# A change to a kernel

A Trainium2 kernel in raw Bass. Each change is traced through the code before it is run; then its result is given, and at the end why.

## The inputs

The reference program's inputs, by name, type and shape:

~~~text
L0_attn_a_resid: float32 [4, 1024, 256]
L0_attn_a_norm_w: float32 [256]
L0_attn_a_skip_w: float32 [512, 256]
L0_attn_a_in_w: float32 [512, 256]
L0_attn_a_conv_w: float32 [512, 4]
L0_attn_a_conv_b: float32 [512]
L0_attn_a_wd1: float32 [128, 512]
L0_attn_a_wd2: float32 [512, 128]
L0_attn_a_wd2_b: float32 [512]
L0_attn_a_wB: float32 [16, 512]
L0_attn_a_wC: float32 [16, 512]
L0_attn_a_A_log: float32 [512, 16]
L0_attn_a_W_D: float32 [512]
L0_attn_a_out_w: float32 [256, 512]
L0_attn_b_Wq: float32 [256, 256]
L0_attn_b_Wk: float32 [256, 256]
L0_attn_b_Wv: float32 [256, 256]
L0_attn_b_Wu: float32 [256, 256]
L0_attn_b_Wo: float32 [256, 256]
L0_ffn_W_q: float32 [256, 128]
L0_ffn_keys: float32 [2, 64, 64]
L0_ffn_down_embed: float32 [512, 256]
L0_ffn_up_embed: float32 [512, 256]
L0_ffn_gate_w: float32 [256, 1024]
L0_ffn_up_w: float32 [256, 1024]
L0_ffn_down_w: float32 [1024, 256]
~~~

## The kernel

This version passes the check below. Parts that the changes do not touch are left out, as marked.

~~~python
from contextlib import ExitStack
import numpy as np
import concourse.bass as bass
from concourse import mybir
FP32 = mybir.dt.float32
FP32R = mybir.dt.float32r
BF16 = mybir.dt.bfloat16
ALU = mybir.AluOpType
ACT = mybir.ActivationFunctionType
AX = mybir.AxisListType
P = 128
BATCH, SEQ, D = 4, 1024, 256
TOKENS = BATCH * SEQ
CHUNK = 512
CHUNKS = TOKENS // CHUNK
TILES = CHUNK // P
KD = D // P
E, N, R, TAPS = 512, 16, 128, 4
KE = E // P
EPS = 1e-5
EXP_LN_SET = "natural_log_exp_and_others"
# ... lines 22 to 25 left out
class Chain:
    def __init__(self, eng, sem):
        self.eng, self.sem, self.base, self.k = eng, sem, 0, 0
    def link(self, ins):
        self.k += 1
        ins.then_inc(self.sem, 1)
        self.eng.wait_ge(self.sem, self.base + self.k)
    def enter(self, i, steps):
        self.outer, self.steps = self.base + self.k, steps
        self.base, self.k = self.outer + i * steps, 0
    def leave(self, times):
        assert self.k == self.steps, f"{self.k} links in the loop's body"
        self.base, self.k = self.outer + times * self.steps, 0
def in_time(ap):
    return ap.rearrange("x (b p h) -> x b h p", b=2, h=2)
# ... lines 41 to 44 left out
def mamba(nc, res, dram, shared, norms):
# ... lines 46 to 48 left out
    with ctx:
        def sb(name, shape, dt=FP32):
            return ctx.enter_context(nc.sbuf_tensor("m_" + name, shape, dt))
        def sem(name):
            return ctx.enter_context(nc.semaphore("m_" + name))
        def ps(name, shape):
            return ctx.enter_context(nc.psum_tensor("m_" + name, shape, FP32))
        early = shared.high[:, 1, :].rearrange("p (m d e) -> p m d e", m=2, d=KD)
# ... lines 57 to 69 left out
        ident = shared.ident
# ... lines 71 to 73 left out
        mhalf = sb("mhalf", [P, 2, TILES])
        nothing = sb("nothing", [P, KE, TAPS - 1])
        pause = sb("pause", [P, 2])
        stats = sb("stats", [P, TILES, 6])
        mv = sb("mv", [P, 2, TILES, 2])
# ... lines 79 to 89 left out
        gate = [blocks(shared.even[:, 1, :]), sb("gate", [P, TILES, E])[:, :, :]]
# ... lines 91 to 120 left out
        dve_own, act_own, pool_own = sem("dve_own"), sem("act_own"), sem("pool_own")
# ... lines 122 to 192 left out
        FETCH, PARTS = SECOND_LAST + C_RING, PIECES * KE
# ... lines 194 to 830 left out
        self.turned = sb("turned", [P, KE * TAPS * P + KE * (TAPS - 1 + CHUNK)])
# ... lines 832 to 834 left out
        self.zs = nc.alloc_sbuf_tensor_at("zs", [P, 2, KD, CHUNK], FP32R, offset=at_z)
        self.late = sb("late", [P, KD * P + 2 * 2 * KEYS])
        self.ident = sb("ident", [P, P])
        self.wq = self.late[:, 0:KD * P].rearrange("p (k w) -> p k w", k=KD)
        self.keyz = self.late[:, KD * P:].rearrange("p (t h k) -> p t h k", t=2, h=2)
        self.QT = self.turned[:, 0:CHUNKS * CHUNK].rearrange("p (c t) -> p c t", c=CHUNKS)
class Between:
    def __init__(self, nc, sb):
        at = nc.sbuf_base
        self.SW = sb("SW", [P, 2, TILES * TOP * KEYS])
        self.z = nc.alloc_sbuf_tensor_at("z_att", [P, 2, KD, SEQ], FP32R, offset=at)
        self.zn = sb("zns", [P, 2, TILES, D])
class Norms:
    def __init__(self, sb):
        self.mv = sb("mv", [P, CHUNKS * TILES, 2])
        self.var = sb("var", [P, CHUNKS * TILES])
        self.inv = sb("inv", [P, CHUNKS * TILES, 1])
def token_statistics(nc, own, norms, res, stats, mv4, pause, c):
    for j in range(TILES):
        last = nc.vector.bn_stats(stats[:, j, :], res[:, TILES * c + j, :])
    own.link(last)
    nc.vector.memset(pause[:, 0:1], 0.0)
    for j in range(TILES):
# ... lines 858 to 866 stand in the diff
            return ctx.enter_context(nc.sbuf_tensor(f"{name}_{what}", shape, dt))
        def sem(what):
            return ctx.enter_context(nc.semaphore(f"{name}_{what}"))
        def ps(what, shape):
            return ctx.enter_context(nc.psum_tensor(f"{name}_{what}", shape, FP32))
# ... lines 872 to 878 stand in the diff
        qs = sb("qs", [P, 2, CHUNK // 2])
# ... lines 880 to 885 left out
        S, W = (between.SW[:, i, :].rearrange("p (j a b) -> p j a b", j=TILES, a=TOP) for i in range(2))
        zq = W[:, 0:2, :, :].rearrange("p j a b -> p (j a b)").rearrange("p (j d) -> p j d", j=TILES)
        zT = W[:, 2:4, :, :].rearrange("p j a b -> p (j a b)").rearrange("p (k t) -> p k t", k=KD)
        csum = sb("csum", [P, TILES])
        sil = sb("sil", [P, 2, CHUNK])
        prod = between.zn[:, 1, :, :].rearrange("p j d -> p (j d)").rearrange("p (i t) -> p i t", i=2)
        H = [sb("H_hi", [P, KM, CHUNK], FP32R), sb("H_lo", [P, KM, CHUNK], FP32R)]
        psG, psU, psX, psO = (ps(s, [P, 2, CHUNK]) for s in ("psG", "psU", "psX", "psO"))
        zn_ready, turn_full, zhi_ready, z_ready = sem("zn_ready"), sem("turn_full"), sem("zhi_ready"), sem("z_ready")
        zq_ready, turnq_full, zT_ready = sem("zq_ready"), sem("turnq_full"), sem("zT_ready")
        q_full, QT_ready = sem("q_full"), sem("QT_ready")
        var_ready, inv_ready = sem("var_ready"), sem("inv_ready")
# ... lines 898 to 902 left out
        out_full, out_free = sem("out_full"), sem("out_free")
        dve_own, pool_own = sem("dve_own"), sem("pool_own")
        w_low = sem("w_low") if first else None
        SPREAD = [P, TILES, TOP, KEYS]
        next_zn_half = between.zn[:, 1, :, :]
        def tile(t):
            return Rt[:, :, t, :, :]
        stored = sem("stored")
        if first:
            ws_whole, ws_high, next_var, next_inv = sem("ws_whole"), sem("ws_high"), sem("next_var"), sem("next_inv")
            next_zn, next_turned, next_high = sem("next_zn"), sem("next_turned"), sem("next_high")
        block = ctx.enter_context(nc.Block())
        if first:
# ... lines 916 to 931 left out
        def _(pool):
            own = Chain(pool, pool_own)
            def inverse(k, count):
                at = slice(TILES * k, TILES * (k + 1))
                pool.wait_ge(var_ready, count)
                pool.tensor_tensor(norms.inv[:, at, 0], norms.var[:, at], mhalf[:, 0:TILES], ALU.pow).then_inc(inv_ready, 1)
            def chunk(c, n=None, meanwhile=None):
                pool.wait_ge(Rt_ready, c + 1)
                for b in range(2):
                    pool.tensor_tensor(S[:, 2 * b:2 * b + 2, :, :],
# ... lines 942 to 948 stand in the diff
                pool.tensor_tensor(W[:, :, :, :], ex[:, :, 0:TOP].unsqueeze(3).to_broadcast(SPREAD),
                                   ex[:, :, TOP:TOP + KEYS].unsqueeze(2).to_broadcast(SPREAD),
                                   ALU.mult).then_inc(SW_ready, 1)
            def low(i):
                for part in range(KE):
                    at = slice(CHUNK * part, CHUNK * (part + 1))
# ... lines 955 to 958 left out
            if first:
# ... lines 960 to 968 left out
                with pool.Fori(3, 5) as c:
                    chunk(c, c - 1)
                with pool.Fori(5, CHUNKS) as c:
# ... lines 972 to 982 stand in the diff
        @block.tensor
        def _(pe):
# ... lines 985 to 993 left out
            def turned(out, x):
                for k in range(KD):
                    for j in range(TILES):
                        last = nc.tensor.transpose(out[:, k, j * P:(j + 1) * P], x[:, j, k * P:(k + 1) * P], ident[:, :])
                return last
            def asked(out, x):
                for k in range(KD):
                    last = nc.tensor.matmul(out, wq[:, k, :], x[:, k, :], start=k == 0, stop=k == KD - 1)
                return last
# ... lines 1003 to 1009 stand in the diff
                    return [((slice(None), m, k, slice(None)), (slice(None), k, slice(None))) for k in range(KD)]
                pe.wait_ge(g_free, KM * c + i + 1)
                split_mm(psG[:, i % 2, :], upper, z, column(2 * i if i < KH else KH + i)).then_inc(g_full, 1)
# ... lines 1013 to 1023 left out
            def chunk(c, more, n=None):
                pe.wait_ge(z_ready, c + 1)
                start = first and isinstance(c, int) and c == 0
                for i in range(KM):
# ... lines 1028 to 1030 left out
                    if i == 0:
                        pe.wait_ge(qs_ready, c + 1)
                        for b in range(2):
                            for t in range(2):
                                last = nc.tensor.matmul(psX[:, 0, (2 * b + t) * P:(2 * b + t + 1) * P],
                                                        qs[:, t, b * P:(b + 1) * P],
                                                        keyz[:, t, :, :].rearrange("p h k -> p (h k)"),
# ... lines 1038 to 1048 stand in the diff
                for i in range(2):
                    pe.wait_ge(out_free, 2 * c + i + 1)
                    for h in range(2):
# ... lines 1052 to 1058 left out
                        if first and not more and j < 2:
                            pe.wait_ge(next_zn, j + 1)
                            turned((psX, psG)[j], (zn, next_zn_half)[j]).then_inc(next_turned, 1)
# ... lines 1062 to 1064 left out
            if first:
                chunk(0, True)
                with pe.Fori(1, 5) as c:
                    chunk(c, True, c - 1)
# ... lines 1069 to 1083 stand in the diff
            chunk(CHUNKS - 1, False)
        @block.scalar
        def _(act):
            pairs = QT[:, :, :].rearrange("x (t s) (u w) -> x t (s u) w", t=2, u=2)
            def prepare(c, asked):
                if asked is not None:
                    act.wait_ge(QT_ready, asked)
                nc.scalar.activation(qs[:, :, :], pairs[:, :, c, :], ACT.Copy).then_inc(qs_ready, 1)
# ... lines 1092 to 1094 left out
            def keep(k, ps):
                nc.scalar.activation(in_time(QT[:, k, :]), ps.rearrange("x (b h p) -> x b h p", b=2, h=2),
                                     ACT.Copy).then_inc(QT_ready, 1)
# ... lines 1098 to 1100 left out
            def chunk(c, more, n=None, k=None):
                for i in range(KM):
                    act.wait_ge(g_full, KM * c + i + 1)
                    act.wait_ge(u_free, KM * c + i + 1)
                    nc.scalar.activation(sil[:, i % 2, :], psG[:, i % 2, :], ACT.Silu).then_inc(g_free, 1)
                    if i > 0:
                        high(c, i - 1)
                    if i == 0:
                        act.wait_ge(route_full, c + 1)
# ... lines 1110 to 1122 stand in the diff
                        whole = shared.turned[:, 2 * KD * 2 * D:2 * KD * 4 * D].rearrange("p (k w) -> p k w", k=KD)
                        nc.scalar.activation(shared.ws[:, 0, :, :], whole, ACT.Copy).then_inc(ws_high, 1)
                high(c, KM - 1)
                if first and not more:
                    for half, ps in enumerate((psX, psG)):
                        act.wait_ge(next_turned, half + 1)
# ... lines 1129 to 1135 stand in the diff
                chunk(0, True)
                with act.Fori(0, 2) as b:
                    chunk(2 * b + 1, True, 2 * b, b + 2)
                    chunk(2 * b + 2, True, 2 * b + 1, b + 6)
# ... lines 1140 to 1154 stand in the diff
                chunk(6, True)
            chunk(CHUNKS - 1, False)
        @block.vector
        def _(dve):
            own = Chain(dve, dve_own)
            nc.vector.memset(pause[:, 1:2], 0.0).then_inc(g_free, 2)
            nc.vector.memset(pause[:, 2:3], 0.0).then_inc(u_free, 2)
            nc.vector.memset(pause[:, 3:4], 0.0).then_inc(out_free, 2)
            nc.vector.memset(pause[:, 4:5], 0.0).then_inc(lo_ready, 2)
            def normalise(to, c):
                for j in range(TILES):
                    i = TILES * c + j
                    last = nc.vector.tensor_scalar(to[:, j, :], res[:, i, :], norms.mv[:, i, 0:1],
                                                   norms.inv[:, i, 0:1], ALU.subtract, ALU.mult)
                return last
            def statistics(k):
                own.link(token_statistics(nc, own, norms, res, stats, mv4, pause, k))
# ... lines 1172 to 1184 stand in the diff
                dve.wait_ge(Rt_ready, c + 1)
                nc.vector.memset(pause[:, 0:1], 0.0)
# ... lines 1187 to 1211 left out
            def coefficients(c):
# ... lines 1213 to 1221 left out
                nc.vector.tensor_scalar(edge, edge, 1.0, None, ALU.add).then_inc(C_ready, 1)
            def product(c, i):
# ... lines 1224 to 1226 left out
                nc.vector.tensor_tensor(prod[:, i % 2, :], psU[:, i % 2, :], sil[:, i % 2, :],
                                        ALU.mult).then_inc(u_free, 1)
            def low(c, i):
# ... lines 1230 to 1236 stand in the diff
                        low(c, i - 1)
                    if i == 0:
# ... lines 1239 to 1244 stand in the diff
                        nc.vector.tensor_scalar(norms.var[:, 0:SEQ_TILES], norms.mv[:, 0:SEQ_TILES, 1], EPS, None,
                                                ALU.add).then_inc(next_var, 1)
                    if i == KH + 1 and more:
                        normalise(zn, c + 1).then_inc(zn_ready, 1)
# ... lines 1249 to 1251 left out
                if first and not more:
# ... lines 1253 to 1261 left out
                    for half, ps in enumerate((psX, psG)):
                        dve.wait_ge(next_high, half + 1)
                        at = slice(half * CHUNK, (half + 1) * CHUNK)
                        nc.vector.tensor_tensor(between.z[:, 1, :, at], ps[:, :, :],
                                                between.z[:, 0, :, at].bitcast(FP32), ALU.subtract)
                for i in range(2):
                    dve.wait_ge(out_full, 2 * c + i + 1)
                    x = res[:, :, :].rearrange("p (s h) d -> p s (h d)", h=2)[:, 2 * c + i, :]
# ... lines 1270 to 1281 stand in the diff
                    question(2, 0, 1)
                def start_third():
# ... lines 1284 to 1292 left out
                chunk(4, True)
                with dve.Fori(5, CHUNKS - 1) as c:
                    own.enter(c - 5, 9)
# ... lines 1296 to 1315 stand in the diff
HEADS, HD = 16, 16
SEQ_TILES = SEQ // P
Q_SCALE = 0.25
def attention(nc, res, dram, norms, shared, between):
    ctx = ExitStack()
    with ctx:
        def sb(what, shape, dt=FP32):
            return ctx.enter_context(nc.sbuf_tensor("a_" + what, shape, dt))
        def sem(what):
            return ctx.enter_context(nc.semaphore("a_" + what))
# ... lines 1326 to 1328 left out
        KV_COLUMNS, Q_COLUMNS, U_COLUMNS = 0, 2 * D, 3 * D
        wo = sb("wo", [P, KD, D])
        ident = shared.ident
        same_head = sb("same_head", [P, P])
        mhalf = sb("mhalf", [P, TILES, HEADS])
        pause = sb("pause", [P, 6])
        stats = sb("stats", [P, TILES, 6])
        mv4 = sb("mv4", [P, TILES, 2])
        zn = between.zn[:, :, :, :].rearrange("p h j d -> p (h j) d")
        z = [between.z[:, part, :, :] for part in range(2)]
        kv = sb("kv", [P, SEQ_TILES, 2 * D])
        qT = shared.z[:, :, :, :].rearrange("p a k t -> p (a k t)").rearrange("p (k t) -> p k t", k=KD)
        kvh = sb("kvh", [P, KD, P])
        square = sb("square", [P, SEQ_TILES, D])
# ... lines 1343 to 1348 stand in the diff
        acc = ps("acc", [P, 2, CHUNK])
        ou = ps("ou", [P, TILES, 2 * D])
        w_o, const_ready = sem("w_o"), sem("const_ready")
        turn_full, z_high, z_low = sem("turn_full"), sem("z_high"), sem("z_low")
        var_ready, inv_ready, zn_ready = sem("var_ready"), sem("inv_ready"), sem("zn_ready")
        ring_full, ring_free = sem("ring_full"), sem("ring_free")
        acc_full, kvh_ready, ou_full, ou_free = sem("acc_full"), sem("kvh_ready"), sem("ou_full"), sem("ou_free")
# ... lines 1356 to 1362 stand in the diff
        assert FIRST_Q == KV + SEQ_TILES
        def start(b):
            return FIRST + JOBS * b
# ... lines 1366 to 1370 left out
        def _(pool):
# ... lines 1372 to 1377 left out
            pool.affine_select(out=blocks, in_=blocks, compare_op=ALU.is_ge, fill=0.0, base=HD - 1,
                               pattern=[[HD, P // HD], [0, HD]], channel_multiplier=-1).then_inc(const_ready, 1)
            def inverse_norms(b):
                for h in range(HALVES):
# ... lines 1382 to 1394 stand in the diff
                terms = [(a[i], b[j]) for a, b in terms for i, j in ((0, 0), (0, 1), (1, 0))]
                for n, (a, b) in enumerate(terms):
                    last = nc.tensor.matmul(out, a, b, start=n == 0, stop=n == len(terms) - 1)
# ... lines 1398 to 1433 stand in the diff
                    for g in range(KD):
                        i = KD * half + g
                        pe.wait_ge(ring_free, first + i - 1)
                        at = Q_COLUMNS + g * P
                        split_mm(ring[:, i % 2, :], [([m[:, k, at:at + P] for m in w],
                                                      [x[:, k, half * CHUNK:(half + 1) * CHUNK] for x in z])
                                                     for k in range(KD)]).then_inc(ring_full, 1)
            def heads_out(b, half):
                for t in range(TILES * half, TILES * (half + 1)):
                    j = t % TILES
                    pe.wait_ge(ou_free, SEQ_TILES * b + t + 1)
                    split_mm(ou[:, j, D:], [([x[:, k, t * P:(t + 1) * P] for x in z],
                                             [m[:, k, U_COLUMNS:U_COLUMNS + D] for m in w]) for k in range(KD)])
                    if t == 0:
                        pe.wait_ge(ring_free, start(b))
                        pe.wait_ge(kvh_ready, b + 1)
                    for g in range(KD):
# ... lines 1451 to 1466 stand in the diff
                    for h in range(2):
                        for g in range(KD):
                            last = nc.tensor.matmul(acc[:, i, h * D:(h + 1) * D],
# ... lines 1470 to 1475 stand in the diff
            with pe.Fori(0, BATCH - 1) as b:
# ... lines 1477 to 1497 stand in the diff
                    act.wait_ge(ring_full, first + j + 1)
                    nc.scalar.activation(kv[:, j, 0:D], ring[:, j % 2, 0:D], ACT.Relu, scale=Q_SCALE)
                    nc.scalar.activation(kv[:, j, D:], ring[:, j % 2, D:], ACT.Copy).then_inc(ring_free, 1)
            def queries(first):
                for half in range(HALVES):
                    for g in range(KD):
                        i = KD * half + g
                        act.wait_ge(ring_full, first + i + 1)
                        nc.scalar.activation(qT[:, g, half * CHUNK:(half + 1) * CHUNK], ring[:, i % 2, :], ACT.Relu,
                                             scale=Q_SCALE).then_inc(ring_free, 1)
            def heads_out(b, half):
                for t in range(TILES * half, TILES * (half + 1)):
                    act.wait_ge(ou_full, SEQ_TILES * b + t + 1)
                    nc.scalar.activation(square[:, t, :], ou[:, t % TILES, 0:D], ACT.Square).then_inc(square_ready, 1)
                    nc.scalar.activation(su[:, t, :], ou[:, t % TILES, D:], ACT.Silu).then_inc(su_ready, 1)
            def back(first):
                for i in range(2):
                    act.wait_ge(ring_full, first + i + 1)
                    nc.scalar.activation(ogT[:, 2 * i:2 * i + 2, :].rearrange("p h d -> p (h d)"), ring[:, i, :],
                                         ACT.Copy).then_inc(ring_free, 1)
            keys_values(KV)
            queries(FIRST_Q)
            with act.Fori(0, BATCH - 1) as b:
# ... lines 1521 to 1523 left out
                keys_values(start(b) + KV)
                back(start(b) + BACK[0])
                queries(start(b) + Q)
# ... lines 1527 to 1534 stand in the diff
            nc.vector.memset(pause[:, 2:3], 0.0).then_inc(out_free, 2)
            nc.vector.memset(pause[:, 3:4], 0.0).then_inc(ou_free, TILES)
            def normalise(n):
                dve.wait_ge(inv_ready, n)
                for half in range(HALVES):
                    for j in range(TILES * half, TILES * (half + 1)):
                        i = SEQ_TILES * n + j
                        last = nc.vector.tensor_scalar(zn[:, j, :], res[:, i, :], norms.mv[:, i, 0:1],
                                                       norms.inv[:, i, 0:1], ALU.subtract, ALU.mult)
                    last.then_inc(zn_ready, 1)
            def low_z(n, half):
# ... lines 1546 to 1616 stand in the diff
            return ctx.enter_context(nc.sbuf_tensor(name, shape, dt))
        res = sb("res", [P, TOKENS // P, D])
        shared, norms = Shared(nc, sb), Norms(sb)
# ... lines 1620 to 1666 left out
~~~

## The check

Each version is built for the chip and then run in the instruction-level simulator with its race detector on. The run must end, and the outputs must be finite and agree with the reference within bounds. A version can fail by a data race, a semaphore race, a deadlock, NaN or inf, wrong values, a read of memory that it has not written, or a refusal by the build. The simulator fills memory that was never written with NaN and refuses most reads of bytes that still belong to an earlier tile.

## Change 1, to the kernel above

~~~diff
--- before.py
+++ after.py
@@ -858,9 +858,9 @@
         last = nc.vector.bn_aggr(mv4[:, j, :], stats[:, j, :])
     own.link(last)
     return nc.vector.tensor_copy(norms.mv[:, :, :].rearrange("p (c j) v -> p c j v", j=TILES)[:, c, :, :], mv4[:, :, :])
+ASKED_FIRST, LATE_TILES = (CHUNKS // 2, 0), slice(TILES * 5, TILES * CHUNKS)
 def ffn(nc, res, dram, name, shared, between, norms, first, out=None):
     ASKED = {1: 2, 2: 6, 3: 3, 4: 7} if first else {0: 1, 1: 5, 2: 2, 3: 6, 4: 3, 5: 7}
-    Q0, Z0 = (0, 0) if first else (2, 1)
     ctx = ExitStack()
     with ctx:
         def sb(what, shape, dt=FP32):
@@ -872,7 +872,7 @@
         keyz, ident, wq, QT = shared.keyz, shared.ident, shared.wq, shared.QT
         z = [shared.zs[:, part, :, :] for part in range(2)]
         pause = sb("pause", [P, 5])
-        mhalf = sb("mhalf", [P, SEQ_TILES])
+        mhalf = sb("mhalf", [P, 3 * TILES])
         stats = sb("stats", [P, TILES, 6])
         mv4 = sb("mv4", [P, TILES, 2])
         zn = between.zn[:, 0, :, :]
@@ -942,7 +942,7 @@
                                        Rt[:, b, 0, :, 0:TOP].unsqueeze(3).to_broadcast([P, 2, TOP, KEYS]),
                                        Rt[:, b, 1, :, :].unsqueeze(2).to_broadcast([P, 2, TOP, KEYS]), ALU.add)
                 if n is not None:
-                    pool.wait_ge(q_full, Q0 + n + 1)
+                    pool.wait_ge(q_full, n + 1)
                 if meanwhile is not None:
                     meanwhile(2)
                 pool.wait_ge(ex_ready, c + 1)
@@ -972,11 +972,14 @@
                     chunk(c)
                 pool.wait_ge(next_var, 1)
                 at = slice(0, SEQ_TILES)
-                pool.tensor_tensor(norms.inv[:, at, 0], norms.var[:, at], mhalf[:, :], ALU.pow).then_inc(next_inv, 1)
+                pool.tensor_tensor(norms.inv[:, at, 0], norms.var[:, at], mhalf[:, 0:SEQ_TILES],
+                                   ALU.pow).then_inc(next_inv, 1)
             else:
-                for k in (0, 4, 1, 5, 2, 6, 3, 7):
-                    inverse(k, 1)
-                with pool.Fori(0, 6) as c:
+                chunk(0, 0)
+                pool.wait_ge(var_ready, 1)
+                pool.tensor_tensor(norms.inv[:, LATE_TILES, 0], norms.var[:, LATE_TILES], mhalf[:, :],
+                                   ALU.pow).then_inc(inv_ready, 1)
+                with pool.Fori(1, 6) as c:
                     chunk(c, c)
                 with pool.Fori(6, CHUNKS) as c:
                     chunk(c)
@@ -1003,7 +1006,7 @@
             def turn(c, n):
                 pe.wait_ge(zn_ready, c)
                 if n is not None:
-                    pe.wait_ge(QT_ready, Q0 + n + 1)
+                    pe.wait_ge(QT_ready, n + 1)
                 turned(psX, zn).then_inc(turn_full, 1)
             def hidden(c, i):
                 def column(m):
@@ -1038,11 +1041,11 @@
                                                         start=True, stop=True)
                         last.then_inc(route_full, 1)
                     if i == 1 and n is not None:
-                        pe.wait_ge(zq_ready, Q0 + n + 1)
+                        pe.wait_ge(zq_ready, n + 1)
                         pe.wait_ge(Rt_ready, c + 1)
                         turned(psX, zq).then_inc(turnq_full, 1)
                     if i == 3 and n is not None:
-                        pe.wait_ge(zT_ready, Q0 + n + 1)
+                        pe.wait_ge(zT_ready, n + 1)
                         asked(psX[:, 0, :], zT).then_inc(q_full, 1)
                 if start:
                     pe.wait_ge(w_low, 3)
@@ -1069,15 +1072,6 @@
                 with pe.Fori(5, CHUNKS - 1) as c:
                     chunk(c, True)
             else:
-                pe.wait_ge(zq_ready, 1)
-                turned(psX, zn).then_inc(turnq_full, 1)
-                pe.wait_ge(zq_ready, 2)
-                turned(psU, zq).then_inc(turnq_full, 1)
-                pe.wait_ge(zT_ready, 1)
-                asked(psG[:, 0, :], zT).then_inc(q_full, 1)
-                pe.wait_ge(zT_ready, 2)
-                asked(psG[:, 1, :], prod).then_inc(q_full, 1)
-                pe.wait_ge(QT_ready, 2)
                 with pe.Fori(0, 6) as c:
                     chunk(c, True, c)
                 chunk(6, True)
@@ -1110,13 +1104,13 @@
                         nc.scalar.activation(Rt[:, :, :, :, :].rearrange("p b t h k -> p (b t h k)"), psX[:, 0, :],
                                              ACT.Copy).then_inc(Rt_ready, 1)
                     if i == 2 and k is not None:
-                        act.wait_ge(turnq_full, Q0 + n + 1)
+                        act.wait_ge(turnq_full, n + 1)
                         nc.scalar.activation(zT, psX[:, :, :], ACT.Copy).then_inc(zT_ready, 1)
                     if i == 3:
                         act.wait_ge(dif_ready, c + 1)
                         nc.scalar.activation(ex[:, :, :], ex[:, :, :], ACT.Exp).then_inc(exp_ready, 1)
                     if i == 4 and k is not None:
-                        act.wait_ge(q_full, Q0 + n + 1)
+                        act.wait_ge(q_full, n + 1)
                         keep(k, psX[:, 0, :])
                     if i == 6 and first and not more:
                         act.wait_ge(ws_whole, 16)
@@ -1129,7 +1123,7 @@
                         nc.scalar.activation(between.z[:, 0, :, half * CHUNK:(half + 1) * CHUNK], ps[:, :, :],
                                              ACT.Copy).then_inc(next_high, 1)
                 if more:
-                    prepare(c + 1, None if k is None else Q0 + n + 1)
+                    prepare(c + 1, None if k is None else n + 1)
                     high_z(c + 1)
             if first:
                 prepare(0, None)
@@ -1140,15 +1134,7 @@
                 with act.Fori(5, CHUNKS - 1) as c:
                     chunk(c, True)
             else:
-                act.wait_ge(turnq_full, 1)
-                nc.scalar.activation(zT, psX[:, :, :], ACT.Copy).then_inc(zT_ready, 1)
-                nc.scalar.activation(z[0][:, :, :], psX[:, :, :], ACT.Copy).then_inc(zhi_ready, 1)
-                act.wait_ge(turnq_full, 2)
-                nc.scalar.activation(prod[:, :, :], psU[:, :, :], ACT.Copy).then_inc(zT_ready, 1)
-                for i in range(2):
-                    act.wait_ge(q_full, i + 1)
-                    keep(4 * i, psG[:, i, :])
-                prepare(0, Q0)
+                prepare(0, None)
                 with act.Fori(0, 3) as b:
                     chunk(2 * b, True, 2 * b, b + 1)
                     chunk(2 * b + 1, True, 2 * b + 1, b + 5)
@@ -1172,13 +1158,14 @@
                 per_chunk = norms.var[:, :].rearrange("p (c j) -> p c j", j=TILES)
                 nc.vector.tensor_scalar(per_chunk[:, k, :], mv4[:, :, 1], EPS, None, ALU.add).then_inc(var_ready, 1)
             def question(k, n, inverses):
-                dve.wait_ge(inv_ready, inverses)
-                if not (isinstance(n, int) and n + Q0 == 0):
-                    dve.wait_ge(turnq_full, Q0 + n)
+                if inverses is not None:
+                    dve.wait_ge(inv_ready, inverses)
+                if not (isinstance(n, int) and n == 0):
+                    dve.wait_ge(turnq_full, n)
                 normalise(zq, k).then_inc(zq_ready, 1)
-                dve.wait_ge(zq_ready, Q0 + n + 1)
+                dve.wait_ge(zq_ready, n + 1)
             def low_z(c):
-                dve.wait_ge(zhi_ready, c + Z0)
+                dve.wait_ge(zhi_ready, c)
                 nc.vector.tensor_tensor(z[1][:, :, :], psX[:, :, :], z[0][:, :, :].bitcast(FP32),
                                         ALU.subtract).then_inc(z_ready, 1)
             def highest(c):
@@ -1230,7 +1217,7 @@
                 dve.wait_ge(hi_ready, KM * c + i + 1)
                 nc.vector.tensor_tensor(H[1][:, i, :], prod[:, i % 2, :], H[0][:, i, :].bitcast(FP32),
                                         ALU.subtract).then_inc(lo_ready, 1)
-            def chunk(c, more, prepare=None):
+            def chunk(c, more, prepare=None, early=None):
                 for i in range(KM):
                     product(c, i)
                     if i > 0:
@@ -1239,6 +1226,8 @@
                         highest(c)
                     if i == 3:
                         normalise_softmax(c)
+                        if early is not None:
+                            early()
                     if i == KH - 2:
                         coefficients(c)
                     if i == KH and first and not more:
@@ -1270,12 +1259,12 @@
                     nc.vector.tensor_tensor(x, x, psO[:, i, :], ALU.add).then_inc(out_free, 1)
                     if i == 0 and more:
                         low_z(c + 1)
-                if first:
+                if first and more:
                     dve.wait_ge(out_free, 2 * c + 4)
                     nc.vector.memset(pause[:, 0:1], 0.0)
                     token_statistics(nc, own, norms, res, stats, mv4, pause, c)
+            nc.vector.memset(pause[:, 0:1], 0.0).then_inc(z_ready, 1)
             if first:
-                nc.vector.memset(pause[:, 0:1], 0.0).then_inc(z_ready, 1)
                 def start_second():
                     statistics(2)
                     statistics(3)
@@ -1296,20 +1285,16 @@
                     chunk(c, True)
                     own.leave(CHUNKS - 6)
             else:
-                nc.vector.tensor_scalar(norms.var[:, :], norms.mv[:, :, 1], EPS, None, ALU.add).then_inc(var_ready, 1)
-                dve.wait_ge(inv_ready, 1)
-                normalise(zn, 0).then_inc(zq_ready, 1)
-                dve.wait_ge(inv_ready, 2)
-                normalise(zq, 4).then_inc(zq_ready, 1)
-                low_z(0)
-                question(1, 0, 3)
-                dve.wait_ge(q_full, 2)
-                with dve.Fori(0, 2) as b:
-                    own.enter(b, 2 * 7)
-                    chunk(2 * b, True, lambda: question(b + 5, 2 * b + 1, CHUNKS))
-                    chunk(2 * b + 1, True, lambda: question(b + 2, 2 * b + 2, CHUNKS))
-                    own.leave(2)
-                chunk(4, True, lambda: question(7, 5, CHUNKS))
+                def late_statistics():
+                    own.link(token_statistics(nc, own, norms, res, stats, mv4, pause, CHUNKS - 1))
+                    nc.vector.tensor_scalar(norms.var[:, LATE_TILES], norms.mv[:, LATE_TILES, 1], EPS, None,
+                                            ALU.add).then_inc(var_ready, 1)
+                question(1, 0, None)
+                chunk(0, True, lambda: question(5, 1, 1), late_statistics)
+                chunk(1, True, lambda: question(2, 2, None))
+                chunk(2, True, lambda: question(6, 3, None))
+                chunk(3, True, lambda: question(3, 4, None))
+                chunk(4, True, lambda: question(7, 5, None))
                 chunk(5, True)
                 chunk(6, True)
             chunk(CHUNKS - 1, False)
@@ -1343,6 +1328,7 @@
         su = sb("su", [P, SEQ_TILES, D])
         ssq = sb("ssq", [P, SEQ_TILES, HEADS])
         rinv = sb("rinv", [P, SEQ_TILES, HEADS])
+        root = sb("root", [P, TILES, HEADS])
         og = sb("og", [P, SEQ_TILES, D])
         ogT = sb("ogT", [P, TILES, D])
         ring = ps("ring", [P, 2, CHUNK])
@@ -1356,7 +1342,12 @@
         square_ready, su_ready, ssq_ready, rinv_ready, og_ready = (sem(s) for s in (
             "square_ready", "su_ready", "ssq_ready", "rinv_ready", "og_ready"))
         out_full, out_free = sem("out_full"), sem("out_free")
-        dve_own, pool_own = sem("dve_own"), sem("pool_own")
+        next_var, next_inv, next_zn, next_turned = (sem(s) for s in ("next_var", "next_inv", "next_zn", "next_turned"))
+        next_high, next_low, next_zT, next_asked = (sem(s) for s in ("next_high", "next_low", "next_zT", "next_asked"))
+        root_ready = sem("root_ready")
+        dve_own, act_own, pool_own = sem("dve_own"), sem("act_own"), sem("pool_own")
+        zT = [kv[:, KD * i:KD * (i + 1), :] for i in range(2)]
+        EARLY = slice(0, TILES * 5)
         FIRST_Q, FIRST = 8, 12
         KV, BACK, Q, JOBS = 0, (8, 14), 10, 16
         HALVES = SEQ // CHUNK
@@ -1382,13 +1373,19 @@
                     pool.wait_ge(ssq_ready, HALVES * b + h + 1)
                     at = slice(TILES * h, TILES * (h + 1))
                     pool.tensor_tensor(rinv[:, at, :], ssq[:, at, :], mhalf[:, :, :], ALU.pow).then_inc(rinv_ready, 1)
-            pool.wait_ge(var_ready, 1)
             for n in range(1, BATCH):
+                pool.wait_ge(var_ready, 1 if n < BATCH - 1 else 2)
                 at = slice(SEQ_TILES * n, SEQ_TILES * (n + 1))
                 pool.tensor_tensor(norms.inv[:, at, 0], norms.var[:, at], mhalf[:, 0, 0:SEQ_TILES],
                                    ALU.pow).then_inc(inv_ready, 1)
-            with pool.Fori(0, BATCH) as b:
+            with pool.Fori(0, BATCH - 1) as b:
                 inverse_norms(b)
+            pool.wait_ge(next_var, 1)
+            pool.tensor_tensor(norms.inv[:, EARLY, 0], norms.var[:, EARLY],
+                               mhalf[:, :, :].rearrange("p j h -> p (j h)")[:, EARLY], ALU.pow).then_inc(next_inv, 1)
+            for t in range(TILES):
+                pool.wait_ge(ssq_ready, HALVES * (BATCH - 1) + t + 1)
+                pool.tensor_tensor(rinv[:, t, :], ssq[:, t, :], mhalf[:, t, :], ALU.pow).then_inc(rinv_ready, 1)
         @block.tensor
         def _(pe):
             def split_mm(out, terms):
@@ -1398,36 +1395,38 @@
                 return last
             def turn(n, half, first):
                 pe.wait_ge(zn_ready, HALVES * n + half + 1)
+                if half == 1:
+                    pe.wait_ge(out_free, 2 * HALVES * (n - 1) + 2)
                 for k in range(KD):
-                    if half == 1:
-                        pe.wait_ge(z_low, KD * HALVES * n + k + 1)
-                    elif not (isinstance(n, int) and n == 0):
+                    if half == 0:
                         pe.wait_ge(ring_free, first - 1 + k)
                     for j in range(TILES):
-                        last = nc.tensor.transpose(ring[:, k, j * P:(j + 1) * P],
+                        last = nc.tensor.transpose((ring, acc)[half][:, k, j * P:(j + 1) * P],
                                                    zn[:, TILES * half + j, k * P:(k + 1) * P], ident[:, :])
                     last.then_inc(turn_full, 1)
             def heads_kv(n, first, j):
                 pe.wait_ge(ring_free, first + j + 1)
-                if j == 0 and not (isinstance(n, int) and n == 0):
-                    pe.wait_ge(out_free, 2 * HALVES * (n - 1) + 2)
+                if j == 0:
+                    pe.wait_ge(z_low, KD * HALVES * (n + 1))
                 for g in range(KD):
                     last = nc.tensor.matmul(acc[:, g, 0:P], kv[:, j, g * P:(g + 1) * P],
                                             kv[:, j, D + g * P:D + (g + 1) * P], start=j == 0,
                                             stop=j == SEQ_TILES - 1)
                 if j == SEQ_TILES - 1:
                     last.then_inc(acc_full, 1)
-            def keys_values(n, first):
+            def keys_values(n, first, behind=None):
                 for j in range(SEQ_TILES):
-                    if j < 2:
-                        pe.wait_ge(z_low, KD * HALVES * n + KD + j + 1)
-                    else:
+                    if j == 0:
+                        pe.wait_ge(z_low, KD * HALVES * n + KD)
+                    elif j > 1:
                         pe.wait_ge(ring_free, first + j - 1)
                     split_mm(ring[:, j % 2, :], [([x[:, k, j * P:(j + 1) * P] for x in z],
                                                   [m[:, k, KV_COLUMNS:KV_COLUMNS + 2 * D] for m in w])
                                                  for k in range(KD)]).then_inc(ring_full, 1)
                     if j > 0:
                         heads_kv(n, first, j - 1)
+                if behind is not None:
+                    behind()
                 heads_kv(n, first, SEQ_TILES - 1)
             def queries(first):
                 for half in range(HALVES):
@@ -1451,16 +1450,16 @@
                         last = nc.tensor.matmul(ou[:, j, g * P:(g + 1) * P], qT[:, g, t * P:(t + 1) * P],
                                                 kvh[:, g, :], start=True, stop=True)
                     last.then_inc(ou_full, 1)
+            def output_turn(b, half, i, first):
+                pe.wait_ge(ring_free, first + i - 1)
+                for h in range(2):
+                    t = TILES * half + 2 * i + h
+                    pe.wait_ge(og_ready, SEQ_TILES * b + t + 1)
+                    for g in range(KD):
+                        last = nc.tensor.transpose(ring[:, i, (2 * h + g) * P:(2 * h + g + 1) * P],
+                                                   og[:, t, g * P:(g + 1) * P], ident[:, :])
+                last.then_inc(ring_full, 1)
             def output(b, half, first):
-                for i in range(2):
-                    pe.wait_ge(ring_free, first + i - 1)
-                    for h in range(2):
-                        t = TILES * half + 2 * i + h
-                        pe.wait_ge(og_ready, SEQ_TILES * b + t + 1)
-                        for g in range(KD):
-                            last = nc.tensor.transpose(ring[:, i, (2 * h + g) * P:(2 * h + g + 1) * P],
-                                                       og[:, t, g * P:(g + 1) * P], ident[:, :])
-                    last.then_inc(ring_full, 1)
                 for i in range(2):
                     pe.wait_ge(ring_free, first + i + 1)
                     pe.wait_ge(out_free, 2 * HALVES * b + 2 * half + i + 1)
@@ -1470,6 +1469,20 @@
                                                     ogT[:, 2 * i + h, g * P:(g + 1) * P], wo[:, g, :],
                                                     start=g == 0, stop=g == KD - 1)
                     last.then_inc(out_full, 1)
+            def next_turn(i, to):
+                pe.wait_ge(next_zn, i + 1)
+                for k in range(KD):
+                    for j in range(TILES):
+                        last = nc.tensor.transpose(to[:, k, j * P:(j + 1) * P],
+                                                   zn[:, TILES * i + j, k * P:(k + 1) * P], ident[:, :])
+                last.then_inc(next_turned, 1)
+            def next_query(i):
+                pe.wait_ge(next_zT, i + 1)
+                pe.wait_ge(ou_free, SEQ_TILES * BATCH + i + 1)
+                for k in range(KD):
+                    last = nc.tensor.matmul(ou[:, i, :], shared.wq[:, k, :], zT[i][:, k, :], start=k == 0,
+                                            stop=k == KD - 1)
+                last.then_inc(next_asked, 1)
             keys_values(0, KV)
             queries(FIRST_Q)
             pe.wait_ge(w_o, 16)
@@ -1477,21 +1490,37 @@
                 for half in range(HALVES):
                     heads_out(b, half)
                     turn(b + 1, half, start(b))
-                keys_values(b + 1, start(b) + KV)
+                keys_values(b + 1, start(b) + KV, lambda: output_turn(b, 0, 0, start(b) + BACK[0]))
+                output_turn(b, 0, 1, start(b) + BACK[0])
                 pe.wait_ge(kvh_ready, b + 2)
                 output(b, 0, start(b) + BACK[0])
                 queries(start(b) + Q)
+                for i in range(2):
+                    output_turn(b, 1, i, start(b) + BACK[1])
                 output(b, 1, start(b) + BACK[1])
-            for half in range(HALVES):
-                heads_out(BATCH - 1, half)
-            for half in range(HALVES):
-                output(BATCH - 1, half, start(BATCH - 1) + 2 * half)
+            b, first = BATCH - 1, start(BATCH - 1)
+            heads_out(b, 0)
+            pe.wait_ge(ring_free, first)
+            next_turn(0, ring)
+            heads_out(b, 1)
+            pe.wait_ge(out_free, 2 * HALVES * b + 2)
+            next_turn(1, acc)
+            pe.wait_ge(next_zT, 1)
+            output_turn(b, 0, 0, first)
+            next_query(0)
+            output_turn(b, 0, 1, first)
+            next_query(1)
+            pe.wait_ge(next_low, 1)
+            output(b, 0, first)
+            for i in range(2):
+                output_turn(b, 1, i, first + 2)
+            output(b, 1, first + 2)
         @block.scalar
         def _(act):
             def turned(n, half):
                 for k in range(KD):
                     act.wait_ge(turn_full, KD * (HALVES * n + half) + k + 1)
-                    nc.scalar.activation(z[0][:, k, half * CHUNK:(half + 1) * CHUNK], ring[:, k, :],
+                    nc.scalar.activation(z[0][:, k, half * CHUNK:(half + 1) * CHUNK], (ring, acc)[half][:, k, :],
                                          ACT.Copy).then_inc(z_high, 1)
             def keys_values(first):
                 for j in range(SEQ_TILES):
@@ -1527,8 +1556,21 @@
                 back(start(b) + BACK[1])
             for half in range(HALVES):
                 heads_out(BATCH - 1, half)
-            for half in range(HALVES):
-                back(start(BATCH - 1) + 2 * half)
+            nc.scalar.preload_act_table_set(EXP_LN_SET)
+            own = Chain(act, act_own)
+            late = slice(TILES, SEQ_TILES)
+            act.wait_ge(ssq_ready, HALVES * (BATCH - 1) + TILES + 1)
+            own.link(nc.scalar.activation(rinv[:, late, :], ssq[:, late, :], ACT.Ln))
+            nc.scalar.activation(rinv[:, late, :], rinv[:, late, :], ACT.Exp, scale=-0.5).then_inc(root_ready, 1)
+            act.wait_ge(next_turned, 2)
+            nc.scalar.activation(shared.zs[:, 0, :, :], acc[:, :, :], ACT.Copy).then_inc(next_high, 1)
+            back(start(BATCH - 1))
+            nc.scalar.preload_act_table(ACT.Silu)
+            for i, k in enumerate(ASKED_FIRST):
+                act.wait_ge(next_asked, i + 1)
+                nc.scalar.activation(in_time(shared.QT[:, k, :]), ou[:, i, :].rearrange("x (b h p) -> x b h p", b=2, h=2),
+                                     ACT.Copy)
+            back(start(BATCH - 1) + 2)
         @block.vector
         def _(dve):
             own = Chain(dve, dve_own)
@@ -1546,71 +1588,110 @@
                 for k in range(KD):
                     dve.wait_ge(z_high, KD * (HALVES * n + half) + k + 1)
                     at = slice(half * CHUNK, (half + 1) * CHUNK)
-                    nc.vector.tensor_tensor(z[1][:, k, at], ring[:, k, :], z[0][:, k, at].bitcast(FP32),
+                    nc.vector.tensor_tensor(z[1][:, k, at], (ring, acc)[half][:, k, :], z[0][:, k, at].bitcast(FP32),
                                             ALU.subtract).then_inc(z_low, 1)
             def keep_kv(n):
                 dve.wait_ge(acc_full, n + 1)
                 for g in range(KD):
                     last = nc.vector.tensor_tensor(kvh[:, g, :], acc[:, g, 0:P], same_head[:, :], ALU.mult)
                 last.then_inc(kvh_ready, 1)
-            def square_sums(b, half):
-                at = slice(TILES * half, TILES * (half + 1))
-                for t in range(TILES * half, TILES * (half + 1)):
-                    dve.wait_ge(square_ready, SEQ_TILES * b + t + 1)
-                    last = nc.vector.reduce_sum(ssq[:, t, :], square[:, t, :].rearrange("p (h w) -> p h w", w=HD),
-                                                AX.X)
-                own.link(last)
+            def square_sums(t, at):
+                own.link(t)
                 nc.vector.tensor_scalar(ssq[:, at, :], ssq[:, at, :], 1.0 / HD, 1e-24, ALU.mult,
                                         ALU.max).then_inc(ssq_ready, 1)
-            def gate(b, half):
+            def gate(b, t):
+                dve.wait_ge(su_ready, SEQ_TILES * b + t + 1)
+                nc.vector.tensor_tensor(og[:, t, :], su[:, t, :], ou[:, t % TILES, 0:D], ALU.mult).then_inc(ou_free, 1)
+                dve.wait_ge(square_ready, SEQ_TILES * b + t + 1)
+                return nc.vector.reduce_sum(ssq[:, t, :], square[:, t, :].rearrange("p (h w) -> p h w", w=HD), AX.X)
+            def gates(b, half):
                 for t in range(TILES * half, TILES * (half + 1)):
-                    dve.wait_ge(su_ready, SEQ_TILES * b + t + 1)
-                    nc.vector.tensor_tensor(og[:, t, :], su[:, t, :], ou[:, t % TILES, 0:D],
-                                            ALU.mult).then_inc(ou_free, 1)
+                    last = gate(b, t)
+                square_sums(last, slice(TILES * half, TILES * (half + 1)))
+            def scaled(t):
+                o = og[:, t, :].rearrange("p (h w) -> p h w", w=HD)
+                nc.vector.tensor_tensor(o, o, rinv[:, t, :].unsqueeze(2).to_broadcast([P, HEADS, HD]),
+                                        ALU.mult).then_inc(og_ready, 1)
             def scale(b, half):
                 dve.wait_ge(rinv_ready, HALVES * b + half + 1)
                 dve.wait_ge(ou_free, SEQ_TILES * b + TILES * (half + 2))
                 for t in range(TILES * half, TILES * (half + 1)):
-                    o = og[:, t, :].rearrange("p (h w) -> p h w", w=HD)
-                    nc.vector.tensor_tensor(o, o, rinv[:, t, :].unsqueeze(2).to_broadcast([P, HEADS, HD]),
-                                            ALU.mult).then_inc(og_ready, 1)
-            def add_output(b, half):
+                    scaled(t)
+            def add_output(b, half, last=False):
                 for i in range(2):
                     dve.wait_ge(out_full, 2 * HALVES * b + 2 * half + i + 1)
                     x = res[:, :, :].rearrange("p (s h) d -> p s (h d)", h=2)[:, TILES * b + 2 * half + i, :]
                     nc.vector.tensor_tensor(x, x, acc[:, i, :], ALU.add).then_inc(out_free, 1)
+                if last:
+                    return None
                 dve.wait_ge(out_free, 2 * HALVES * b + 2 * half + 4)
                 nc.vector.memset(pause[:, 0:1], 0.0)
-                token_statistics(nc, own, norms, res, stats, mv4, pause, HALVES * b + half)
-            def sequence(b, behind):
+                return token_statistics(nc, own, norms, res, stats, mv4, pause, HALVES * b + half)
+            def sequence(b):
                 for half in range(HALVES):
-                    square_sums(b, half)
-                    gate(b, half)
-                    if behind > 0:
-                        low_z(b + 1, half)
+                    gates(b, half)
+                    low_z(b + 1, half)
                 scale(b, 0)
                 scale(b, 1)
-                if behind > 0:
-                    keep_kv(b + 1)
+                keep_kv(b + 1)
+            def next_normalise():
+                dve.wait_ge(next_inv, 1)
+                for half, k in enumerate(ASKED_FIRST):
+                    for j in range(TILES):
+                        i = TILES * k + j
+                        last = nc.vector.tensor_scalar(zn[:, TILES * half + j, :], res[:, i, :], norms.mv[:, i, 0:1],
+                                                       norms.inv[:, i, 0:1], ALU.subtract, ALU.mult)
+                    last.then_inc(next_zn, 1)
+            def last_sequence(b):
+                for t in range(TILES):
+                    square_sums(gate(b, t), slice(t, t + 1))
+                dve.wait_ge(next_turned, 1)
+                nc.vector.tensor_copy(zT[0], ring[:, :, :]).then_inc(next_zT, 1)
+                gates(b, 1)
+                dve.wait_ge(next_turned, 2)
+                nc.vector.tensor_copy(zT[1], acc[:, :, :]).then_inc(next_zT, 1)
+                dve.wait_ge(ou_free, SEQ_TILES * (b + 1) + TILES)
+                for t in range(TILES):
+                    dve.wait_ge(rinv_ready, HALVES * b + t + 1)
+                    scaled(t)
+                dve.wait_ge(next_high, 1)
+                nc.vector.tensor_tensor(shared.zs[:, 1, :, :], acc[:, :, :], shared.zs[:, 0, :, :].bitcast(FP32),
+                                        ALU.subtract).then_inc(next_low, 1)
+                late = slice(TILES, SEQ_TILES)
+                dve.wait_ge(root_ready, 1)
+                own.link(nc.vector.tensor_tensor(root[:, :, :], ssq[:, late, :], rinv[:, late, :], ALU.mult))
+                own.link(nc.vector.scalar_tensor_tensor(root[:, :, :], root[:, :, :], -0.5, rinv[:, late, :],
+                                                        ALU.mult, ALU.mult))
+                own.link(nc.vector.scalar_tensor_tensor(rinv[:, late, :], root[:, :, :], 1.5, rinv[:, late, :],
+                                                        ALU.add, ALU.mult))
+                for t in range(TILES, SEQ_TILES):
+                    scaled(t)
                 add_output(b, 0)
-                if behind > 1:
-                    normalise(b + 2)
-                add_output(b, 1)
+                add_output(b, 1, True)
             nc.vector.memset(pause[:, 0:1], 0.0).then_inc(z_low, KD * HALVES)
             nc.vector.memset(pause[:, 1:2], 0.0).then_inc(turn_full, KD * HALVES)
             nc.vector.memset(pause[:, 4:5], 0.0).then_inc(z_high, KD * HALVES)
             nc.vector.memset(pause[:, 5:6], 0.0).then_inc(zn_ready, HALVES)
-            nc.vector.tensor_scalar(norms.var[:, SEQ_TILES:], norms.mv[:, SEQ_TILES:, 1], EPS, None,
-                                    ALU.add).then_inc(var_ready, 1)
+            for at in (slice(SEQ_TILES, SEQ_TILES * (BATCH - 1)), slice(SEQ_TILES * (BATCH - 1), None)):
+                if at.stop is None:
+                    own.link(token_statistics(nc, own, norms, res, stats, mv4, pause, CHUNKS - 1))
+                nc.vector.tensor_scalar(norms.var[:, at], norms.mv[:, at, 1], EPS, None, ALU.add).then_inc(var_ready, 1)
             normalise(1)
             dve.wait_ge(const_ready, 1)
             keep_kv(0)
             with dve.Fori(0, BATCH - 2) as b:
                 own.enter(b, 6)
-                sequence(b, 2)
+                sequence(b)
+                add_output(b, 0)
+                normalise(b + 2)
+                add_output(b, 1)
                 own.leave(BATCH - 2)
-            sequence(BATCH - 2, 1)
-            sequence(BATCH - 1, 0)
+            sequence(BATCH - 2)
+            own.link(add_output(BATCH - 2, 0))
+            nc.vector.tensor_scalar(norms.var[:, EARLY], norms.mv[:, EARLY, 1], EPS, None, ALU.add).then_inc(next_var, 1)
+            add_output(BATCH - 2, 1)
+            next_normalise()
+            last_sequence(BATCH - 1)
 def program(nc, dram, out):
     with ExitStack() as ctx:
         def sb(name, shape, dt=FP32):
~~~

### Trace

1. Hunks in order.
- `ASKED_FIRST = (4, 0)`, `LATE_TILES = 20:32`; `Q0`, `Z0` removed; ffn `mhalf` grows to 12 columns.
- ffn pool, pe, act: waits lose `Q0`; the second ffn's prologues go; one late `pow` over tiles 20:32.
- ffn dve: `question` and `low_z` rebased, hook `early`, statistics only `if first and more`, `z_ready` seeded in both ffns, second ffn unrolled.
- attention: tile `root`, `next_*` semaphores, `zT` as views of `kv`, `EARLY = 0:20`.
- attention pool: split `var_ready`, `next_inv`, per-tile `rinv` for b=3.
- attention pe: `turn` half 1 goes to `acc`, `output_turn` split out, `next_turn`, `next_query`.
- attention act: Ln/Exp, writes to `shared.zs` and `shared.QT`.
- attention dve: `gates`, `scaled`, `next_normalise`, `last_sequence`.

2. Second ffn counts. `zq_ready`: `question(1,0)` gives 1, pe chunk 0 waits n+1=1. `question(5,1,1)` waits `turnq_full` 1 and `inv_ready` 1; pool raises the latter after `chunk(0,0)`, which needs `q_full` 1 (pe, i=3) and `ex_ready` 1, both before the dve prepare hook needs them, then `var_ready` 1 from `late_statistics` at i=3. The position of the hook is left out. `zhi_ready` c: `high_z(1)` gives 1, `low_z(1)` waits 1. Shapes: 12 columns against `mhalf[:, :]` of 12. The memset of `mhalf` is left out. `late_statistics` writes `mv` rows 28:32 while the normalisations nearby read other rows. Counts agree.

3. Ring counts. `start(b) = 12+16b`; keys_values 8, back 2, queries 4, back 2 make 16. `heads_kv(n, first, j)` waits `ring_free` first+j+1. `output_turn(b,0,0,start+8)` waits start+7: act has emptied job 6, the last user of slot 0. `output_turn(b,0,1)` waits start+8. Both slots are covered.

4. Does `turn` half 1 into `acc` collide with earlier readers? n=1: `out_free` 2 is the seed. The reader `keep_kv(0)` raises `kvh_ready` 1, which pe waits in `heads_out` at t=0. n=2: `out_free` 6 = 2 + four adds of b=0. `heads_kv` j=0 waits `z_low` 4(n+1): seed 4 plus four `low_z` increments gives 8 for n=1, so both halves are read before `acc` is overwritten.

5. `keys_values(n)` j=0 waits `z_low` 4n+2: both ring slots are released by `low_z` half 0, which itself waited `z_high`. Tiles j=4..7 read half 1 of `z`; they are issued after `heads_kv(…,0)` at j=1 with its wait for 4(n+1). For n=0 the values 2 and 4 come from one seed of 4. `output(b,0)` waits `kvh_ready` b+2; dve order is `scale`, `scale`, `keep_kv`, and `acc_full` comes from `heads_kv` 7, issued after `output_turn` needing `og_ready` 8b+2, raised by `scale(b,0)` earlier. No cycle.

6. Chain links: each `Fori` trip has `gates` 2 and two `token_statistics` of 2, total 6, matching `own.enter(b, 6)`.

7. dve same-engine hazards in `gate` and `scaled`. `og` written in `gate`, reread in `scale` behind `ou_free` 8b+4(half+2): seed 4 + 8b + 4 for half 0, satisfied exactly. In `last_sequence`, `ou_free` 36 = 4+32 covers all gates. `reduce_sum` to `ssq`: `own.link(last)` links the last reduce only, with dve a FIFO queue. Is `ssq[t]` overwritten while pool still reads it from b-1? `scale` waited `rinv_ready` for both halves earlier on dve, which closes it.

8. `ssq_ready` for b=3: 6 before, per tile 7..10, `gates(3,1)` gives 11; act waits 6+4+1=11. `rinv_ready` 7..10 matches `HALVES*b+t+1`. Pool's write of `rinv[t]` follows `scaled` of b=2 through later dve links. Newton step: root = ssq·r, then root·(−0.5)·r = −0.5·ssq·r, hmm-free count: first gives s·r, second (s·r·−0.5)·r = −0.5·s·r², third (x+1.5)·r. That is the correct iteration. Ln input is at least 1e-24, finite.

9. `next_normalise` writes `zn`, last read by `turn(3,·)`; `low_z(3,·)` waited `z_high`, which follows `turn_full`. It reads `res` chunks 4 and 0, `mv`, `inv` behind `next_inv`. Chunk 4 statistics come from `add_output(2,0)`, linked before `var[EARLY]`. Does `var/inv[0:20]` clobber values attention needs? `normalise(3)` uses 24:32; `normalise(2)` read 16:24 earlier on dve, before `next_var`. Pool's earlier reads of `var` precede `inv_ready` waits. `mv` 28:32: written at attention start, and `normalise(3)` runs before b=3 statistics. `add_output(2,1)` writes `mv` 20:24, read by nothing until the ffn.

10. `next_turn(0, ring)` waits `ring_free` 60 = start(3): `back` of b=2 done. `zT[0]` overwrites `kv[:,0:2]`, last read by `heads_kv(3)`, ordered by `acc_full` in `keep_kv(3)`. `output_turn(3,0,0,60)` follows `next_zT` 1. `next_turn(1, acc)` waits `out_free` 14 = 2+12.

11. Two readers of `acc`. After `next_turned` 2, dve runs `tensor_copy(zT[1], acc[:, :, :])` and act runs `activation(shared.zs[:, 0, :, :], acc[:, :, :])`. Are they ordered? dve: `gates(3,1)` raises `ssq_ready` 11, waits `next_turned` 2, copies. act: waits `ssq_ready` 11, Ln, Exp, waits `next_turned` 2, copies. `ssq_ready` 11 is raised before the dve copy; act waits on neither `next_zT` nor any later dve increment. dve's `next_high` wait stands after its copy. Both read both banks of `acc` on all four quadrants, released by the same increment. The Trainium skill, PSUM — Partial Sum Buffer, states that two engines on one bank × quadrant collide, ScalarE read against VectorE read included. Elsewhere these pairs are serialised: `low_z` waits `z_high`; `gate` waits `su_ready`, raised by act's last read of that `ou` bank. This pair has no such line.

12. `next_query(i)` writes `ou[:, i, :]` behind `ou_free` 33+i, i.e. gate of t=4+i, which used slot i and followed act's reads. act's copy to `QT` waits `next_asked`. `QT` aliases `turned`; `shared.z` (qT) may overlap it, with the layout lines left out. By then `heads_out(3,1)` has finished, since `next_asked` follows it on pe, where matmuls complete in order. `shared.zs` against `w` or `shared.z`: `at_z` is left out; the write follows `next_turned` 2, after `heads_out(3,1)`. Whether `shared.wq` holds the second ffn's weights before `next_query` depends on lines left out.

13. `output(3,0)` waits `next_low` 1, after both act's and dve's final reads of `acc`; `next_zT` 2 was waited in `next_query(1)`. New operands: `tensor_copy` PSUM to SBUF in fp32, shapes [P,2,512] on both sides; the `ou` output is 512 columns, one bank. `root` adds 256 bytes.

14. Weighing. Counts, chain links and write-after-read orders close. The one open place is step 11: an unordered ScalarE and VectorE read of the same `acc` banks, a PSUM bank conflict by the skill's rule. Against it stands that both are reads, so the values stay right if the detector counts only writes or only true overlap in time; Ln and Exp delay act somewhat. The check lists bank conflicts among races, so the forecast is a data race, with a pass as the second likelihood.

Verdict before the run: it fails with a data race (chance of passing: 42 in 100).

### Result

The version failed with a data race.

~~~text
PsumBankConflict: PSUM bank conflict (core 0): Activation READ(a_acc) and the earlier DVE READ(a_acc) both use PSUM bank 2, partitions 0-31, and nothing orders them: the earlier instruction is DVE instruction #1638 and engine Activation is only synchronized with DVE instructions through #1637.
Prior Instruction I-15129 : DVE TensorCopy wait:S[a_next_turned]>=2 out=[dt.float32@a_kv_set+1024:[[4096, 128], [1, 1024]]] in=[dt.float32@a_acc_set:[[1024, 128], [1, 1024]]]  update:S[a_next_zT]++1
Current Instruction I-14501 : ACT Activation wait:S[a_next_turned]>=2 out=[dt.float32r@zs_52_set:[[2048, 128], [1, 1024]]] in=[dt.float32@a_acc_set:[[1024, 128], [1, 1024]], 0, 1, 0] func=ActivationFunctionType.Copy  update:S[a_next_high]++1
~~~

## Trying a fix

Step 11 found it: Activation I-14501 and DVE I-15129 both read `a_acc` after `a_next_turned` 2, with no edge between them. The DVE copy raises `next_zT` to 2, so a repair can have Activation wait for that count; `low_z` already uses the reverse order.

~~~diff
--- before.py
+++ after.py
@@ -1564,4 +1564,5 @@
             nc.scalar.activation(rinv[:, late, :], rinv[:, late, :], ACT.Exp, scale=-0.5).then_inc(root_ready, 1)
             act.wait_ge(next_turned, 2)
+            act.wait_ge(next_zT, 2)
             nc.scalar.activation(shared.zs[:, 0, :, :], acc[:, :, :], ACT.Copy).then_inc(next_high, 1)
             back(start(BATCH - 1))
~~~

Completion of the DVE copy raises `next_zT` to 2, so the ScalarE read of both `acc` banks follows it. Before that copy DVE needs only `heads_out` increments from ScalarE, which come earlier, and its `next_high` wait stands after it, so no cycle appears. No space or count changes. The risk left is a later fault that this stop hid, such as the aliases of `shared.zs` and `shared.QT`, the unrolled second ffn, or the Newton step's accuracy. Chance of passing: 74 in 100.

The patched version stopped with an error in the simulator.

~~~text
RuntimeError: Attempt to update semaphore #156 g_pool_own but uncleared and last updated by m_bank3_full
~~~

### A second try, on top of the first

The first fault is gone: the run now stops in the second feed-forward part, and another fault shows. Semaphore #156, now `g_pool_own`, was last updated under the name `m_bank3_full` and never cleared. The `ffn` hunks add no semaphore, while attention gains ten: eight `next_*`, `root_ready` and `act_own`. Likely numbers are handed out onward from part to part, so these ten push the last part's numbers onto those of `mamba`; the allocator is not printed. A repair can return the ten. Attention's old semaphores are finished at fixed totals: `zn_ready` 8, `turn_full`, `z_high` and `z_low` 16, `kvh_ready` and `acc_full` 4, `var_ready` 2, `inv_ready` 3. The new signals come from the same engines, so they can count on from there. Clearing numbers would rest on lines left out.

~~~diff
--- before.py
+++ after.py
@@ -1343,8 +1343,5 @@
             "square_ready", "su_ready", "ssq_ready", "rinv_ready", "og_ready"))
         out_full, out_free = sem("out_full"), sem("out_free")
-        next_var, next_inv, next_zn, next_turned = (sem(s) for s in ("next_var", "next_inv", "next_zn", "next_turned"))
-        next_high, next_low, next_zT, next_asked = (sem(s) for s in ("next_high", "next_low", "next_zT", "next_asked"))
-        root_ready = sem("root_ready")
-        dve_own, act_own, pool_own = sem("dve_own"), sem("act_own"), sem("pool_own")
+        dve_own, pool_own = sem("dve_own"), sem("pool_own")
         zT = [kv[:, KD * i:KD * (i + 1), :] for i in range(2)]
         EARLY = slice(0, TILES * 5)
@@ -1352,4 +1349,5 @@
         KV, BACK, Q, JOBS = 0, (8, 14), 10, 16
         HALVES = SEQ // CHUNK
+        SEEN = KD * HALVES * BATCH
         assert FIRST_Q == KV + SEQ_TILES
         def start(b):
@@ -1381,7 +1379,7 @@
             with pool.Fori(0, BATCH - 1) as b:
                 inverse_norms(b)
-            pool.wait_ge(next_var, 1)
+            pool.wait_ge(var_ready, 3)
             pool.tensor_tensor(norms.inv[:, EARLY, 0], norms.var[:, EARLY],
-                               mhalf[:, :, :].rearrange("p j h -> p (j h)")[:, EARLY], ALU.pow).then_inc(next_inv, 1)
+                               mhalf[:, :, :].rearrange("p j h -> p (j h)")[:, EARLY], ALU.pow).then_inc(inv_ready, 1)
             for t in range(TILES):
                 pool.wait_ge(ssq_ready, HALVES * (BATCH - 1) + t + 1)
@@ -1471,17 +1469,17 @@
                     last.then_inc(out_full, 1)
             def next_turn(i, to):
-                pe.wait_ge(next_zn, i + 1)
+                pe.wait_ge(zn_ready, HALVES * BATCH + i + 1)
                 for k in range(KD):
                     for j in range(TILES):
                         last = nc.tensor.transpose(to[:, k, j * P:(j + 1) * P],
                                                    zn[:, TILES * i + j, k * P:(k + 1) * P], ident[:, :])
-                last.then_inc(next_turned, 1)
+                last.then_inc(turn_full, 1)
             def next_query(i):
-                pe.wait_ge(next_zT, i + 1)
+                pe.wait_ge(kvh_ready, BATCH + i + 1)
                 pe.wait_ge(ou_free, SEQ_TILES * BATCH + i + 1)
                 for k in range(KD):
                     last = nc.tensor.matmul(ou[:, i, :], shared.wq[:, k, :], zT[i][:, k, :], start=k == 0,
                                             stop=k == KD - 1)
-                last.then_inc(next_asked, 1)
+                last.then_inc(acc_full, 1)
             keys_values(0, KV)
             queries(FIRST_Q)
@@ -1506,10 +1504,10 @@
             pe.wait_ge(out_free, 2 * HALVES * b + 2)
             next_turn(1, acc)
-            pe.wait_ge(next_zT, 1)
+            pe.wait_ge(kvh_ready, BATCH + 1)
             output_turn(b, 0, 0, first)
             next_query(0)
             output_turn(b, 0, 1, first)
             next_query(1)
-            pe.wait_ge(next_low, 1)
+            pe.wait_ge(z_low, SEEN + 1)
             output(b, 0, first)
             for i in range(2):
@@ -1558,16 +1556,16 @@
                 heads_out(BATCH - 1, half)
             nc.scalar.preload_act_table_set(EXP_LN_SET)
-            own = Chain(act, act_own)
             late = slice(TILES, SEQ_TILES)
             act.wait_ge(ssq_ready, HALVES * (BATCH - 1) + TILES + 1)
-            own.link(nc.scalar.activation(rinv[:, late, :], ssq[:, late, :], ACT.Ln))
-            nc.scalar.activation(rinv[:, late, :], rinv[:, late, :], ACT.Exp, scale=-0.5).then_inc(root_ready, 1)
-            act.wait_ge(next_turned, 2)
-            act.wait_ge(next_zT, 2)
-            nc.scalar.activation(shared.zs[:, 0, :, :], acc[:, :, :], ACT.Copy).then_inc(next_high, 1)
+            nc.scalar.activation(rinv[:, late, :], ssq[:, late, :], ACT.Ln).then_inc(z_high, 1)
+            act.wait_ge(z_high, SEEN + 1)
+            nc.scalar.activation(rinv[:, late, :], rinv[:, late, :], ACT.Exp, scale=-0.5).then_inc(z_high, 1)
+            act.wait_ge(turn_full, SEEN + 2)
+            act.wait_ge(kvh_ready, BATCH + 2)
+            nc.scalar.activation(shared.zs[:, 0, :, :], acc[:, :, :], ACT.Copy).then_inc(z_high, 1)
             back(start(BATCH - 1))
             nc.scalar.preload_act_table(ACT.Silu)
             for i, k in enumerate(ASKED_FIRST):
-                act.wait_ge(next_asked, i + 1)
+                act.wait_ge(acc_full, BATCH + i + 1)
                 nc.scalar.activation(in_time(shared.QT[:, k, :]), ou[:, i, :].rearrange("x (b h p) -> x b h p", b=2, h=2),
                                      ACT.Copy)
@@ -1637,5 +1635,5 @@
                 keep_kv(b + 1)
             def next_normalise():
-                dve.wait_ge(next_inv, 1)
+                dve.wait_ge(inv_ready, BATCH)
                 for half, k in enumerate(ASKED_FIRST):
                     for j in range(TILES):
@@ -1643,22 +1641,22 @@
                         last = nc.vector.tensor_scalar(zn[:, TILES * half + j, :], res[:, i, :], norms.mv[:, i, 0:1],
                                                        norms.inv[:, i, 0:1], ALU.subtract, ALU.mult)
-                    last.then_inc(next_zn, 1)
+                    last.then_inc(zn_ready, 1)
             def last_sequence(b):
                 for t in range(TILES):
                     square_sums(gate(b, t), slice(t, t + 1))
-                dve.wait_ge(next_turned, 1)
-                nc.vector.tensor_copy(zT[0], ring[:, :, :]).then_inc(next_zT, 1)
+                dve.wait_ge(turn_full, SEEN + 1)
+                nc.vector.tensor_copy(zT[0], ring[:, :, :]).then_inc(kvh_ready, 1)
                 gates(b, 1)
-                dve.wait_ge(next_turned, 2)
-                nc.vector.tensor_copy(zT[1], acc[:, :, :]).then_inc(next_zT, 1)
+                dve.wait_ge(turn_full, SEEN + 2)
+                nc.vector.tensor_copy(zT[1], acc[:, :, :]).then_inc(kvh_ready, 1)
                 dve.wait_ge(ou_free, SEQ_TILES * (b + 1) + TILES)
                 for t in range(TILES):
                     dve.wait_ge(rinv_ready, HALVES * b + t + 1)
                     scaled(t)
-                dve.wait_ge(next_high, 1)
+                dve.wait_ge(z_high, SEEN + 3)
                 nc.vector.tensor_tensor(shared.zs[:, 1, :, :], acc[:, :, :], shared.zs[:, 0, :, :].bitcast(FP32),
-                                        ALU.subtract).then_inc(next_low, 1)
+                                        ALU.subtract).then_inc(z_low, 1)
                 late = slice(TILES, SEQ_TILES)
-                dve.wait_ge(root_ready, 1)
+                dve.wait_ge(z_high, SEEN + 2)
                 own.link(nc.vector.tensor_tensor(root[:, :, :], ssq[:, late, :], rinv[:, late, :], ALU.mult))
                 own.link(nc.vector.scalar_tensor_tensor(root[:, :, :], root[:, :, :], -0.5, rinv[:, late, :],
@@ -1690,5 +1688,5 @@
             sequence(BATCH - 2)
             own.link(add_output(BATCH - 2, 0))
-            nc.vector.tensor_scalar(norms.var[:, EARLY], norms.mv[:, EARLY, 1], EPS, None, ALU.add).then_inc(next_var, 1)
+            nc.vector.tensor_scalar(norms.var[:, EARLY], norms.mv[:, EARLY, 1], EPS, None, ALU.add).then_inc(var_ready, 1)
             add_output(BATCH - 2, 1)
             next_normalise()
~~~

Attention again takes as many semaphores as in the passing kernel, so the last part should get its former numbers. Each added increment comes after the counted ones on its own engine, and every new wait lies above the old total: `turn_full` 17 and 18, `z_high` 17 to 19, `kvh_ready` and `acc_full` 5 and 6, `zn_ready` 9 and 10, `z_low` 17, `var_ready` 3, `inv_ready` 4. The wait order stays. The risks are a miscounted total, an allocator that works otherwise, or a later fault in the unrolled second part. Chance of passing: 66 in 100.

The patched version passed the check.

The pass bears out both repairs: ScalarE now reads `acc` after VectorE's copy, and with ten semaphores fewer the second stop is gone. How semaphore numbers are given out stays a guess, because the allocator is not printed, and neither version was run on a chip. The patch cures the fault; it gives up the overlap of the two reads. "Each added increment comes after the counted ones on its own engine" is false for `turn_full` and `z_high`: VectorE seeds 4 of each, ordered only through waits. The first try's "needs only `heads_out` increments from ScalarE" holds for VectorE's own waits in `last_sequence`, but its wait for `next_turned` also rests, through TensorE, on `ring_free` 60 from ScalarE's `back` of b=2. Those increments come earlier on ScalarE too, so there is still no cycle.

## Why change 1 failed

The rule comes from the Trainium skill, PSUM — Partial Sum Buffer: two engines may not use one bank and quadrant at once, two readers included. Before and after the change `z_high` orders ScalarE's reads in `turned` before VectorE's in `low_z`. Among the reads of `acc` that the change adds are VectorE's copy to `zT[1]` and ScalarE's copy to `shared.zs`; both wait for `next_turned` 2, and neither is ordered after the other.

The second stop has its own rule: a semaphore that takes over a used number with a count still in it must be cleared before its first increment, since a wait for at least a count could pass on what an earlier part left in it. The passing kernel stayed clear of this, likely because its parts together took ten numbers fewer; how numbers are given out is not printed.

A chip is harmed when the reads overlap (not run): the same page reports a collision error and mostly wrong data for colliding readers.

The trace in hindsight. Step 11 decided it: it named the two readers of `acc`, the shared `next_turned` 2 and the misplaced `next_high` wait. One premise of step 14 is false: the check as printed lists data races but does not name bank conflicts; only the result shows that one is counted as a data race. Step 8 first gives the second product as −0.5·ssq·r, a slip that the same step puts right as −0.5·s·r². The counts recompute: `ssq_ready` 11, `out_free` 14, `ou_free` 36 and 33 + i, `ring_free` 60.

The result settles the doubt of step 14: the detector counts read against read and goes by missing order, so the delay from Ln and Exp is no protection.

Step 1 lists the `next_*` semaphores, but no step adds up what attention's ten new ones cost the parts after it. That was the second fault, which the first one hid. Steps 2 (position of the hook, memset of `mhalf`) and 12 (`at_z`, layout of `turned`, contents of `shared.wq`) rested on left-out lines; the patched version leaves those places as they were and passes.

To carry over. When a change lets two engines access the same PSUM bank and quadrant, even if both only read, check that a wait or a chain of waits puts one access after the completion of the other. A common wait on the producer's semaphore does not keep them off the same bank. Count the semaphores that a change adds, too: a later part may be given numbers that were never cleared.
